# Second layer norm and its transposed copy moved from the Vector engine to the Scalar engine, with new interleave points in the scan pipeline

A Trainium2 kernel in raw Bass, reviewed for correctness before it was run.

## The reference

~~~python
import numpy as np
import jax
import jax.numpy as jnp
def _softmax(x, axis=-1):
    return jax.nn.softmax(x, axis=axis)
def _gelu(x):
    return jax.nn.gelu(x, approximate=True)
def _silu(x):
    return jax.nn.silu(x)
def _sigmoid(x):
    return jax.nn.sigmoid(x)
def _layernorm(x, axis=-1, eps=1e-05):
    m = jnp.mean(x, axis=axis, keepdims=True)
    v = jnp.var(x, axis=axis, keepdims=True)
    return (x - m) / jnp.sqrt(v + eps)
def _scatter_add(tgt, idx, src, axis=0):
    return tgt.at[idx].add(src)
def _segment_sum(src, seg, n):
    return jax.ops.segment_sum(src, seg, n)
kernel_name = 'mk_flamingo_gated_d1_seqx_r8_a998d9'
def setup_inputs(seed: int=0):
    np.random.seed(seed)
    _w = jnp.asarray
    def _rec_inputs():
        import jax
        import jax.numpy as jnp
        _rk = jax.random.key(seed)
        x = 4.136e-05 + 0.9999 * jax.random.normal(jax.random.fold_in(_rk, 1), (4, 256, 256), jnp.float32)
        _lenS = 256 - jax.random.randint(jax.random.fold_in(_rk, 7), (4,), 0, max(1, 256 // 4) + 1, jnp.int32)
        _lenS2 = 256 - jax.random.randint(jax.random.fold_in(_rk, 8), (4,), 0, max(1, 256 // 4) + 1, jnp.int32)
        _ctx_1024P = jax.random.normal(jax.random.fold_in(_rk, 11), (4, 16, 128), jnp.float32)
        _ctx_1024c = jax.random.dirichlet(jax.random.fold_in(_rk, 511), 0.3 * jnp.ones((16,), jnp.float32), (4, 256))
        _ctx_1024t = jnp.einsum('bsk,bkd->bsd', _ctx_1024c, _ctx_1024P)
        _ctx_1024t = _ctx_1024t * jax.lax.rsqrt(jnp.mean(jnp.square(_ctx_1024t)) + 1e-12) * 0.953939
        ctx_1024 = -0.000292821 + 1.00034 * (_ctx_1024t + 0.3 * jax.random.normal(jax.random.fold_in(_rk, 611), (4, 256, 128), jnp.float32))
        _g = jax.random.normal(jax.random.fold_in(_rk, 9001), (2, 1), jnp.float32)
        _g = jnp.sign(_g) * jnp.maximum(jnp.abs(_g), 1.0) + (_g == 0) * 1.0
        g_xattn = _g[0]
        g_ffn = _g[1]
        return (x, ctx_1024, g_xattn, g_ffn)
    x, ctx_1024, g_xattn, g_ffn = _rec_inputs()
    def _L0_xattn_setup():
        import jax, jax.numpy as jnp
        import numpy as np
        import math
        B, L, DM = (2, 256, 128)
        DS, DC, EXP = (16, 4, 2)
        DI = EXP * DM
        DR = math.ceil(DM / 16)
        DT_MIN, DT_MAX, DT_FLOOR = (0.001, 0.1, 0.0001)
        def _ssm_forward(hidden_states, z, in_proj_w, conv_w, conv_b, x_proj_w, dt_proj_w, dt_proj_b, A_log, D):
            b = hidden_states.shape[0]
            x = jnp.einsum('ed,bld->bel', in_proj_w, hidden_states)
            xp = jnp.pad(x, ((0, 0), (0, 0), (DC - 1, 0)))
            xc = jax.lax.conv_general_dilated(xp, conv_w[:, None, :], window_strides=(1,), padding='VALID', dimension_numbers=('NCH', 'OIH', 'NCH'), feature_group_count=DI)
            u = jax.nn.silu(xc + conv_b[None, :, None])
            x_dbl = jnp.einsum('ke,bel->bkl', x_proj_w, u)
            dt_lo = x_dbl[:, :DR]
            Bm = x_dbl[:, DR:DR + DS]
            Cm = x_dbl[:, DR + DS:]
            delta = jax.nn.softplus(jnp.einsum('er,brl->bel', dt_proj_w, dt_lo) + dt_proj_b[None, :, None])
            A = -jnp.exp(A_log)
            def step(state, xs):
                d_t, B_t, C_t, u_t = xs
                dA = jnp.exp(d_t[..., None] * A)
                state = state * dA + (d_t * u_t)[..., None] * B_t[:, None, :]
                y_t = jnp.einsum('ben,bn->be', state, C_t)
                return (state, y_t)
            xs = (jnp.moveaxis(delta, -1, 0), jnp.moveaxis(Bm, -1, 0), jnp.moveaxis(Cm, -1, 0), jnp.moveaxis(u, -1, 0))
            state0 = jnp.zeros((b, DI, DS), delta.dtype)
            _, ys = jax.lax.scan(step, state0, xs)
            y = jnp.moveaxis(ys, 0, -1)
            y = y + D[None, :, None] * u
            y = y * jax.nn.silu(z)
            return jnp.swapaxes(y, 1, 2)
        key = jax.random.key(seed)
        ks = jax.random.split(key, 8)
        hidden_states = jax.random.normal(ks[0], (B, L, DM), jnp.float32)
        z = jax.random.normal(ks[1], (B, DI, L), jnp.float32)
        in_proj_w = jax.random.normal(ks[2], (DI, DM), jnp.float32) * DM ** (-0.5)
        conv_w = jax.random.normal(ks[3], (DI, DC), jnp.float32) * DC ** (-0.5)
        conv_b = jnp.zeros((DI,), jnp.float32)
        x_proj_w = jax.random.normal(ks[4], (DR + 2 * DS, DI), jnp.float32) * DI ** (-0.5)
        dt_std = DR ** (-0.5)
        dt_proj_w = jax.random.uniform(ks[5], (DI, DR), jnp.float32, -dt_std, dt_std)
        dt = jnp.exp(jax.random.uniform(ks[6], (DI,), jnp.float32) * (math.log(DT_MAX) - math.log(DT_MIN)) + math.log(DT_MIN))
        dt = jnp.clip(dt, DT_FLOOR)
        dt_proj_b = dt + jnp.log(-jnp.expm1(-dt))
        A_log = jnp.log(jnp.broadcast_to(jnp.arange(1, DS + 1, dtype=jnp.float32), (DI, DS)))
        D = jnp.ones((DI,), jnp.float32)
        return dict(hidden_states=hidden_states, z=z, in_proj_w=in_proj_w, conv_w=conv_w, conv_b=conv_b, x_proj_w=x_proj_w, dt_proj_w=dt_proj_w, dt_proj_b=dt_proj_b, A_log=A_log, D=D)
    _L0_xattn_all = _L0_xattn_setup()
    _L0_xattn_in = {k: v for k, v in _L0_xattn_all.items() if k in ('in_proj_w', 'conv_w', 'conv_b', 'x_proj_w', 'dt_proj_w', 'dt_proj_b', 'A_log', 'D')}
    del _L0_xattn_all
    def _L0_ffn_setup():
        import jax, jax.numpy as jnp
        import numpy as np
        B, S, D, M, E, K = (4, 256, 256, 512, 8, 2)
        def _routed_moe(x, gate_w, w0, w1, wo):
            T = x.shape[0]
            logits = jnp.einsum('td,de->te', x, gate_w)
            top_logits, top_idx = jax.lax.top_k(logits, K)
            top_w = jax.nn.softmax(top_logits, axis=-1)
            cw = jnp.zeros((T, E), dtype=x.dtype).at[jnp.arange(T)[:, None], top_idx].add(top_w)
            out = jnp.zeros_like(x)
            for e in range(E):
                h = jax.nn.silu(x @ w0[e]) * (x @ w1[e])
                out = out + cw[:, e:e + 1] * (h @ wo[e])
            return out
        key = jax.random.key(seed)
        ks = jax.random.split(key, 5)
        inputs = jax.random.normal(ks[0], (B, S, D), dtype=jnp.float32)
        gate_w = jax.random.normal(ks[1], (D, E), dtype=jnp.float32) * D ** (-0.5)
        w0 = jax.random.normal(ks[2], (E, D, M), dtype=jnp.float32) * D ** (-0.5)
        w1 = jax.random.normal(ks[3], (E, D, M), dtype=jnp.float32) * D ** (-0.5)
        wo = jax.random.normal(ks[4], (E, M, D), dtype=jnp.float32) * M ** (-0.5)
        decoder_segment_ids = jax.random.randint(jax.random.fold_in(key, 1), (B, S), 0, 2).astype(jnp.int32)
        decoder_positions = jnp.tile(jnp.arange(S, dtype=jnp.int32)[None, :], (B, 1))
        return {'inputs': inputs, 'gate_w': gate_w, 'w0': w0, 'w1': w1, 'wo': wo, 'decoder_segment_ids': decoder_segment_ids, 'decoder_positions': decoder_positions}
    _L0_ffn_all = _L0_ffn_setup()
    _L0_ffn_in = {k: v for k, v in _L0_ffn_all.items() if k in ('gate_w', 'w0', 'w1', 'wo', 'decoder_segment_ids', 'decoder_positions')}
    del _L0_ffn_all
    return {'x': x, 'ctx_1024': ctx_1024, 'g_xattn': g_xattn, 'g_ffn': g_ffn, 'L0_xattn_in_proj_w': _L0_xattn_in['in_proj_w'], 'L0_xattn_conv_w': _L0_xattn_in['conv_w'], 'L0_xattn_conv_b': _L0_xattn_in['conv_b'], 'L0_xattn_x_proj_w': _L0_xattn_in['x_proj_w'], 'L0_xattn_dt_proj_w': _L0_xattn_in['dt_proj_w'], 'L0_xattn_dt_proj_b': _L0_xattn_in['dt_proj_b'], 'L0_xattn_A_log': _L0_xattn_in['A_log'], 'L0_xattn_D': _L0_xattn_in['D'], 'L0_ffn_gate_w': _L0_ffn_in['gate_w'], 'L0_ffn_w0': _L0_ffn_in['w0'], 'L0_ffn_w1': _L0_ffn_in['w1'], 'L0_ffn_wo': _L0_ffn_in['wo'], 'L0_ffn_decoder_segment_ids': _L0_ffn_in['decoder_segment_ids'], 'L0_ffn_decoder_positions': _L0_ffn_in['decoder_positions']}
def reference(x, ctx_1024, g_xattn, g_ffn, L0_xattn_in_proj_w, L0_xattn_conv_w, L0_xattn_conv_b, L0_xattn_x_proj_w, L0_xattn_dt_proj_w, L0_xattn_dt_proj_b, L0_xattn_A_log, L0_xattn_D, L0_ffn_gate_w, L0_ffn_w0, L0_ffn_w1, L0_ffn_wo, L0_ffn_decoder_segment_ids, L0_ffn_decoder_positions):
    import jax
    import jax.numpy as jnp
    def _L0_xattn_ref(hidden_states, z, in_proj_w, conv_w, conv_b, x_proj_w, dt_proj_w, dt_proj_b, A_log, D):
        import jax, jax.numpy as jnp
        import numpy as np
        import math
        B, L, DM = (2, 256, 128)
        DS, DC, EXP = (16, 4, 2)
        DI = EXP * DM
        DR = math.ceil(DM / 16)
        DT_MIN, DT_MAX, DT_FLOOR = (0.001, 0.1, 0.0001)
        def _ssm_forward(hidden_states, z, in_proj_w, conv_w, conv_b, x_proj_w, dt_proj_w, dt_proj_b, A_log, D):
            b = hidden_states.shape[0]
            x = jnp.einsum('ed,bld->bel', in_proj_w, hidden_states)
            xp = jnp.pad(x, ((0, 0), (0, 0), (DC - 1, 0)))
            xc = jax.lax.conv_general_dilated(xp, conv_w[:, None, :], window_strides=(1,), padding='VALID', dimension_numbers=('NCH', 'OIH', 'NCH'), feature_group_count=DI)
            u = jax.nn.silu(xc + conv_b[None, :, None])
            x_dbl = jnp.einsum('ke,bel->bkl', x_proj_w, u)
            dt_lo = x_dbl[:, :DR]
            Bm = x_dbl[:, DR:DR + DS]
            Cm = x_dbl[:, DR + DS:]
            delta = jax.nn.softplus(jnp.einsum('er,brl->bel', dt_proj_w, dt_lo) + dt_proj_b[None, :, None])
            A = -jnp.exp(A_log)
            def step(state, xs):
                d_t, B_t, C_t, u_t = xs
                dA = jnp.exp(d_t[..., None] * A)
                state = state * dA + (d_t * u_t)[..., None] * B_t[:, None, :]
                y_t = jnp.einsum('ben,bn->be', state, C_t)
                return (state, y_t)
            xs = (jnp.moveaxis(delta, -1, 0), jnp.moveaxis(Bm, -1, 0), jnp.moveaxis(Cm, -1, 0), jnp.moveaxis(u, -1, 0))
            state0 = jnp.zeros((b, DI, DS), delta.dtype)
            _, ys = jax.lax.scan(step, state0, xs)
            y = jnp.moveaxis(ys, 0, -1)
            y = y + D[None, :, None] * u
            y = y * jax.nn.silu(z)
            return jnp.swapaxes(y, 1, 2)
        return _ssm_forward(hidden_states, z, in_proj_w, conv_w, conv_b, x_proj_w, dt_proj_w, dt_proj_b, A_log, D)
    def _L0_ffn_ref(inputs, gate_w, w0, w1, wo, decoder_segment_ids, decoder_positions):
        import jax, jax.numpy as jnp
        import numpy as np
        B, S, D, M, E, K = (4, 256, 256, 512, 8, 2)
        def _routed_moe(x, gate_w, w0, w1, wo):
            T = x.shape[0]
            logits = jnp.einsum('td,de->te', x, gate_w)
            top_logits, top_idx = jax.lax.top_k(logits, K)
            top_w = jax.nn.softmax(top_logits, axis=-1)
            cw = jnp.zeros((T, E), dtype=x.dtype).at[jnp.arange(T)[:, None], top_idx].add(top_w)
            out = jnp.zeros_like(x)
            for e in range(E):
                h = jax.nn.silu(x @ w0[e]) * (x @ w1[e])
                out = out + cw[:, e:e + 1] * (h @ wo[e])
            return out
        b, s, d = inputs.shape
        x = inputs.reshape(b * s, d)
        out = _routed_moe(x, gate_w, w0, w1, wo)
        return out.reshape(b, s, d)
    x = x + jnp.tanh(g_xattn[0]) * _L0_xattn_ref(ctx_1024, _layernorm(x, axis=-1), L0_xattn_in_proj_w, L0_xattn_conv_w, L0_xattn_conv_b, L0_xattn_x_proj_w, L0_xattn_dt_proj_w, L0_xattn_dt_proj_b, L0_xattn_A_log, L0_xattn_D)
    x = x + jnp.tanh(g_ffn[0]) * _L0_ffn_ref(_layernorm(x, axis=-1), L0_ffn_gate_w, L0_ffn_w0, L0_ffn_w1, L0_ffn_wo, L0_ffn_decoder_segment_ids, L0_ffn_decoder_positions)
    return x
_drawn_inputs = setup_inputs
def setup_inputs(seed=0):
    import zlib
    import numpy as np
    out = dict(_drawn_inputs(seed))
    spreads = {'L0_xattn_conv_b': (0.0, 0.1), 'L0_xattn_D': (1.0, 0.2)}
    factors = {}
    for name, (base, spread) in spreads.items():
        noise = np.random.default_rng([zlib.crc32(name.encode()), seed]).standard_normal(out[name].shape)
        drawn = base * np.exp(spread * noise) if base else spread * noise
        out[name] = jnp.asarray(drawn.astype(out[name].dtype))
    for name, factor in factors.items():
        out[name] = (out[name] * factor).astype(out[name].dtype)
    return out
~~~

## The kernel before

This version passed the check below.

Parts that the change does not touch are left out, as marked.

~~~python
from contextlib import ExitStack
import numpy as np
import concourse.bass as bass
from concourse import mybir
F32 = mybir.dt.float32
F32R = mybir.dt.float32r
I32 = mybir.dt.int32
U32 = mybir.dt.uint32
ALU = mybir.AluOpType
ACT = mybir.ActivationFunctionType
AX_X = mybir.AxisListType.X
P = 128
B, L, DX = 4, 256, 256
DM, DI, DS, DC, DR = 128, 256, 16, 4, 8
E, MH, TOPK = 8, 512, 2
TOK = B * L
NBLK = TOK // P
NQ = 2
QB = B // NQ
QT = QB * L
QBLK = QT // P
CH = P // DS
GRP = 64
NG = DI // GRP
TPG = GRP // CH
TPH = 2 * TPG
SLOTS = (TOK * TOPK - E) // P + E
EPS = 1e-5
PE_POST = (5, 14, 4, 9)
GATE_AT = (20, 36, 52)
RESIDUAL_AT, NORM_AT, XNT_AT, BEST_AT, PLACE_AT = 40, 46, 50, 56, 60
ROOT_AT = 42
LEAD = 4
ACT_UPPER = [(2, 1, 0), (2, 1, 1), (4, 1, 2), (4, 1, 3)] + [(4 * c + 4 + m // 2 * 2, c, m) for c in (2, 3) for m in range(4)]
POOL_LOWER = [(4, (1, 0)), (8, (1, 1)), (12, (2, 0)), (16, (2, 1)), (20, (3, 0)), (24, (3, 1))]
DVE_SPLIT = [(3, 1, 2), (6, 1, 3), (9, 2, None), (13, 3, None), (18, 2, 2), (20, 2, 3), (23, 3, 2), (25, 3, 3)]
UNROLL = 6
POOL_EARLY = 3
ROW = DX + 1
AHEAD = 2
RING = 4
def build(nc, x, ctx_1024, g_xattn, g_ffn, in_proj_w, conv_w, conv_b, x_proj_w, dt_proj_w, dt_proj_b,
          A_log, D, gate_w, w0, w1, wo, out):
    stack = ExitStack()
    with stack:
        def sb(name, shape, dt=F32):
            return stack.enter_context(nc.sbuf_tensor(name, shape, dt))
        def sem(name):
            return stack.enter_context(nc.semaphore(name))
        at_W = -(-nc.sbuf_base // 32) * 32
        W0 = sb("W0", [P, E, 2, MH])
        W1 = sb("W1", [P, E, 2, MH])
        WO = sb("WO", [P, E, 4, DX])
# ... lines 54 to 167 left out
        PD = [stack.enter_context(nc.psum_tensor(f"PD{i}", [P, 512], F32)) for i in range(2)]
        PU = [stack.enter_context(nc.psum_tensor(f"PU{i}", [P, 512], F32)) for i in range(2)]
        PY = stack.enter_context(nc.psum_tensor("PY", [P, 2, QT], F32))
        PZ = [stack.enter_context(nc.psum_tensor(f"PZ{i}", [P, 512], F32)) for i in range(2)]
# ... lines 172 to 177 left out
        CONV = [bank[i] for i in (0, 1)]
        XI = [bank[i] for i in (2, 4)]
        DT = [bank[i][0:DR, :] for i in (5, 1)]
        BC = [[bank[6], bank[0]], [bank[5], bank[6]]]
        DRAW = [bank[i] for i in (3, 7, 2, 4)]
        x_slots = nc.dram_tensor("x_slots", [E * TOK, ROW], F32, kind="Internal").ap()
        y_rows = nc.dram_tensor("y_rows", [TOPK * TOK + P, DX], F32, kind="Internal").ap()
# ... lines 185 to 226 left out
        def lower(eng, c, m, done):
            parts, src, k = part_of(c, m)
            rows, other = slice(GRP * k, GRP * (k + 1)), slice(GRP * (1 - k), GRP * (2 - k))
            eng.wait_ge(hi_ok[c], m + 1)
            eng.tensor_tensor(parts[other, :], src[rows, :], parts[rows, :], ALU.subtract).then_inc(done, 1)
        def delta_and_du(eng, c):
            eng.wait_ge(sp_ln_ok, c + 1)
            eng.wait_ge(base_ok, c + 1)
            eng.tensor_tensor(delta[c], sp_ln[c], sp_rest[c], ALU.add).then_inc(delta_ok[c], 1)
            eng.wait_ge(delta_ok[c], 1)
            eng.tensor_tensor(du[c], delta[c], u[:, c // 2, c % 2, :], ALU.mult).then_inc(du_ok[c], 1)
        @block.sync
        def _(sp):
            sp.dma_start(ctx_sb, ctx_1024.rearrange("b (r p) d -> p (b r) d", p=P)).then_inc(ld["ctx"], 16)
            sp.dma_start(inw, in_proj_w.rearrange("(h p) d -> p h d", p=P)).then_inc(ld["inw"], 16)
            sp.dma_start(convw[:, :, :], conv_w.rearrange("(h p) k -> p h k", p=P)).then_inc(ld["convw"], 16)
            sp.dma_start(xs[:, :, :], x.rearrange("b (r p) d -> p (b r) d", p=P)).then_inc(ld["x"], 16)
            sp.wait_ge(ld["small"], 16 * 7)
            sp.wait_ge(ld["x"], 16)
# ... lines 246 to 278 left out
            for i in range(NBLK):
                sp.wait_ge(comb[1], i + 1)
                sp.dma_start(out[i // 2, (i % 2) * P:(i % 2 + 1) * P, :], xs[:, i, :]).then_inc(stored, 16)
            sp.wait_ge(stored, 16 * NBLK)
        @block.gpsimd
        def _(pool):
# ... lines 285 to 299 left out
            pool.affine_select(out=sum16[:, :, :], in_=sum16[:, :, :], compare_op=ALU.is_ge, fill=0.0, base=0,
                               pattern=[[DS * CH, TPH], [-DS, P]], channel_multiplier=1).then_inc(consts, 1)
            pool.affine_select(out=before[:, :], in_=before[:, :], compare_op=ALU.is_gt, fill=0.0, base=0,
                               pattern=[[1, P]], channel_multiplier=-1).then_inc(consts, 1)
            pool.memset(carry[:, :, 0:1], 0.0).then_inc(consts, 1)
            for tab, pattern in ((iota_e, [[0, QBLK], [1, E]]), (region, [[0, QBLK], [TOK, E]]), (iota_k, [[0, E], [P, NBLK]]),
                                 (iota_s, [[1, SLOTS], [0, E]])):
                pool.iota(tab[:, :, :], pattern=pattern, base=0, channel_multiplier=0,
                          allow_small_or_imprecise_dtypes=True).then_inc(consts, 1)
            pool.iota(iota_8e[:, :], pattern=[[NBLK, E]], base=0, channel_multiplier=0,
                      allow_small_or_imprecise_dtypes=True).then_inc(consts, 1)
            pool.wait_ge(consts, 17)
            pool.affine_select(out=sum16[:, :, :], in_=sum16[:, :, :], compare_op=ALU.is_ge, fill=0.0, base=DS - 1,
                               pattern=[[-DS * CH, TPH], [DS, P]], channel_multiplier=-1).then_inc(consts, 1)
            pool.iota(dest_of[:, :, :], pattern=[[TOK, TOPK], [P, NBLK]], base=0, channel_multiplier=1).then_inc(consts, 1)
            pool.wait_ge(smallT_ps, 1)
# ... lines 316 to 318 left out
            for c in range(2 * NQ):
                pool.wait_ge(relu_ok, c + 1)
                pool.wait_ge(rest_ok, c + 1)
                pool.tensor_tensor(sp_rest[c], sp_relu[c], sp_rest[c], ALU.subtract).then_inc(base_ok, 1)
            pool.wait_ge(base_ok, 2 * NQ)
            for m in range(2):
                lower(pool, 0, m, pool_lo)
                pool.wait_ge(pool_lo, m + 1)
            def times_C(q, at, end):
                pool.wait_ge(bc_ok[q], 2)
                with pool.Fori(0, (end - at) // RING) as t:
                    for i in range(RING):
# ... lines 331 to 333 left out
                        pool.tensor_tensor(hC[:, i % 2, :], states[:, i, :], C_rep[:, q, :],
                                           ALU.mult).then_inc(hc_done, 1)
            at = 0
            for k, (after, (c, m)) in enumerate(POOL_LOWER):
# ... lines 338 to 344 left out
            def split_W1(experts):
                for e in experts:
                    pool.wait_ge(W1_hi_ok, e + 1)
                    pool.tensor_tensor(W1_lo[:, e, :, :].rearrange("p k m -> p (k m)"), W1[:, e, :, :].rearrange("p k m -> p (k m)"),
                                       W1_hi[:, e, :, :].rearrange("p k m -> p (k m)"), ALU.subtract).then_inc(W1_split, 1)
            pool.wait_ge(emptied, 16 * E)
            pool.wait_ge(consts, 19)
            for q in range(NQ):
                if q:
                    split_W1(range(POOL_EARLY))
                pool.wait_ge(xn_ok, (q + 1) * QBLK)
                cut = slice(q * QBLK, (q + 1) * QBLK)
                pool.tensor_copy(row_dest[:, cut, 0], dest_of[:, 0, cut]).then_inc(dest0_ok, 1)
                pool.wait_ge(dest0_ok, q + 1)
                pool.wait_ge(pos_ok, q + 1)
# ... lines 360 to 385 left out
        def _(act):
            for v, vec in enumerate((conv_b, dt_proj_b, D)):
                act.dma_start(vec_rows[2 * v:2 * v + 2, :], vec.rearrange("(h p) -> h p", p=P)).then_inc(ld["small"], 16)
            act.dma_start(xproj_sb[:, :], x_proj_w).then_inc(ld["small"], 16)
            act.dma_start(dtw_sb[:, :, :], dt_proj_w.rearrange("(h p) r -> p h r", p=P)).then_inc(ld["small"], 16)
            act.dma_start(Alog_sb[:, :], A_log.rearrange("(j c) n -> j (c n)", c=CH)).then_inc(ld["small"], 16)
            act.dma_start(gate_sb[:, :, :], gate_w.rearrange("(k p) e -> p k e", p=P)).then_inc(ld["small"], 16)
            for i, gv in enumerate((g_xattn, g_ffn)):
                act.dma_start(gates[:, i:i + 1], gv.rearrange("(a n) -> a n", a=1).to_broadcast((P, 1))).then_inc(ld["gates"], 16)
            act.wait_ge(inwT_ps_ok, 1)
            act.activation(inwT, inwT_ps, ACT.Copy).then_inc(inwT_ok, 1)
            for h in range(2):
                act.wait_ge(tapT_ps, h + 1)
                act.activation(tapwT[:, h, :, :].rearrange("p k e -> p (k e)"), bank[6 + h], ACT.Copy).then_inc(tapT_ok, 1)
            act.wait_ge(ld["gates"], 32)
            act.activation(tg[:, :], gates[:, :], ACT.Tanh).then_inc(tanh_ok, 1)
            act.wait_ge(stats_ok, NBLK * 2 + 1)
            act.activation(std[:, 0, :], vare[:, 0, :], ACT.Sqrt).then_inc(std_ok, 1)
            act.wait_ge(cols_ok, 1)
            def exp_table():
                act.activation(scratch[:, :], tg[0:1, 0:1], ACT.Exp).then_inc(table_ok, 1)
            def silu_u(c):
                q, h = divmod(c, 2)
                if q:
                    act.wait_ge(taps_ok[h], DC)
                else:
                    act.wait_ge(conv_ps, c + 1)
                act.activation(u[:, q, h, :], u[:, q, h, :] if q else CONV[c], ACT.Silu, bias=cols[:, 0, h:h + 1]).then_inc(u_ok, 1)
            def silu_z(i):
                act.activation(zs[:, i, :], xs[:, i, :], ACT.Silu, bias=nmr[:, i:i + 1],
                               scale=rstd[:, 0, i:i + 1]).then_inc(zs_ok, 1)
            act.wait_ge(rstd_ok, 2)
            for i in range(2):
                silu_z(i)
            silu_u(0)
            for i in range(2, 7):
                silu_z(i)
            for c in range(1, 2 * NQ):
                silu_u(c)
            silu_z(7)
            act.wait_ge(Alog_ok, 1)
            act.activation(Aexp[:, :], Aexp[:, :], ACT.Exp).then_inc(Aexp_ok, 1)
            for q in range(NQ):
                for c in (2 * q, 2 * q + 1):
                    act.wait_ge(relu_ok, c + 1)
                    act.activation(sp_exp[c], DRAW[c], ACT.Abs, bias=cols[:, 1, c % 2:c % 2 + 1]).then_inc(abs_ok, 1)
                for c in (2 * q, 2 * q + 1):
                    act.wait_ge(abs_ok, c + 1)
                    act.activation(sp_exp[c], sp_exp[c], ACT.Exp, scale=-1.0).then_inc(sp_exp_ok, 1)
            for c in range(2 * NQ):
                act.wait_ge(sp_exp_ok, c + 1)
                act.activation(sp_ln[c], sp_exp[c], ACT.Ln, bias=1.0).then_inc(sp_ln_ok, 1)
            exp_table()
            act_copy = lambda out, in_: act.activation(out, in_, ACT.Copy)
# ... lines 440 to 443 left out
            act.sem_inc(exp_done, AHEAD)
            def decay(at, end):
                with act.Fori(at // 2, end // 2) as t:
                    for i in range(2):
                        n = 2 * t + i
                        act.wait_ge(d_spread, n + 1)
                        act.wait_ge(scan_done, n + 1)
                        act.activation(dA[:, i, :].rearrange("p (b l) -> p b l", b=QB)[:, :, 1:L],
                                       PD[i][:, :].rearrange("p (b l) -> p b l", b=QB)[:, :, 1:L],
                                       ACT.Exp, scale=Aneg[:, bass.ds(n, 1)]).then_inc(exp_done, 1)
            def root(q):
                act.wait_ge(stats2_ok, (q + 1) * (2 * QBLK + 1))
                act.activation(std[:, 1, q * QBLK:(q + 1) * QBLK], vare[:, 1, q * QBLK:(q + 1) * QBLK], ACT.Sqrt).then_inc(std2_ok, 1)
            at = 0
            for after, c, m in ACT_UPPER:
                if after > at:
                    decay(at, after)
                    at = after
                upper(act, act_copy, c, m)
            decay(at, ROOT_AT)
            root(0)
            act.wait_ge(table_ok, 1)
            exp_table()
            decay(ROOT_AT, NQ * 2 * TPH)
            root(1)
            act.wait_ge(ld["w"], 16 * 3 * E)
            act.wait_ge(turned_ps, NQ * QB)
            for e in range(E):
                if e == E - 1:
                    act.wait_ge(logit_ps, NQ)
                for W, hi, done in ((W1, W1_hi, W1_hi_ok), (W0, W0_hi, W0_hi_ok)):
                    act.activation(hi[:, e, :, :].rearrange("p k m -> p (k m)"), W[:, e, :, :].rearrange("p k m -> p (k m)"),
                                   ACT.Copy).then_inc(done, 1)
            act.wait_ge(gap_ok, 1)
            act.activation(egap[:, :], gap[:, :], ACT.Exp).then_inc(egap_ok, 1)
            act.wait_ge(scattered, 16 * NBLK)
            def xT_out(s, i):
                act.wait_ge(xT_ps, s + 1)
                if not (isinstance(s, int) and s < 2):
                    act.wait_ge(u_ps, s - 1)
                act.activation(xT_hi[i].rearrange("p k t -> p (k t)"), bank[6][:, i * DX:(i + 1) * DX], ACT.Copy).then_inc(xT_ok, 1)
            def silu(s, i):
                act.wait_ge(g_ps, s + 1)
                if not (isinstance(s, int) and s < 2):
                    act.wait_ge(hidT_ps, s - 1)
                act.activation(hid[:, i, :], bank[i][:, :], ACT.Silu).then_inc(silu_ok, 1)
            def y_store(s, i, reused):
                act.wait_ge(y_ps, s + 1)
                if reused is not None:
                    act.wait_ge(y_out[i], reused)
                act.activation(y_tile[i], bank[7][:, i * DX:(i + 1) * DX], ACT.Copy).then_inc(y_sb, 1)
            xT_out(0, 0)
            xT_out(1, 1)
# ... lines 497 to 513 left out
        def _(pe):
# ... lines 515 to 529 left out
            for h in range(2):
                pe.matmul(XI[h].rearrange("p (b l) -> p b l", b=QB), inwT[:, h * P:(h + 1) * P], ctxT[:, QB:, DC - 1:],
                          start=True, stop=True).then_inc(xi_ps, 1)
            pe.wait_ge(ld["small"], 16 * 7)
            for h in range(2):
# ... lines 535 to 550 left out
            def delta_raw(q):
                pe.wait_ge(dt_ok, q + 1)
                for h in range(2):
                    pe.matmul(DRAW[2 * q + h], dtwT[:, h, :], dt_lo[:, q, :], start=True, stop=True).then_inc(draw_ps, 1)
            pe.wait_ge(small_ok, 5)
            pe.wait_ge(u_ok, 2)
# ... lines 557 to 567 left out
            def spread_tile(g, j, n):
                pe.wait_ge(exp_done, n + 1)
                pe.matmul(PD[j % 2][:, :], spread[:, j, :], d_parts[:, bass.ds(g, 1), :].rearrange("p o t -> p (o t)"),
                          start=True, stop=True).then_inc(d_spread, 1)
                pe.wait_ge(dbu_done, n + 1)
                pe.matmul(PU[j % 2][:, :], spread[:, j, :], du_parts[:, bass.ds(g, 1), :].rearrange("p o t -> p (o t)"),
                          start=True, stop=True).then_inc(du_spread, 1)
            def sum_states(h, j, n):
                pe.wait_ge(hc_done, n + 1 + RING)
                pe.matmul(PY[:, bass.ds(h, 1), :].rearrange("p o t -> p (o t)"), sum16[:, j, :], hC[:, j % 2, :],
                          start=(j == 0), stop=(j == TPH - 1)).then_inc(y_done, 1)
            def half(q, it, last=False, hooks={}):
                if q:
                    pe.wait_ge(gz_ok, it - 1)
                for j in range(TPH):
# ... lines 583 to 586 left out
                    if j in hooks:
                        hooks[j]()
            def turn_gz(q):
                pe.wait_ge(gz_ok, 2 * q + 2)
                if q:
                    pe.wait_ge(rank_out, 1)
                for r in range(QB):
# ... lines 594 to 597 left out
                    mm.then_inc(turned_ps, 1)
            def turn_xn(q):
                pe.wait_ge(xn_ok, (q + 1) * QBLK)
                for k in range(2):
                    for r in range(QBLK):
                        mm = pe.transpose(PZ[k][:, r * P:(r + 1) * P], xn[:, q * QBLK + r, k * P:(k + 1) * P], ident[:, :])
                    mm.then_inc(xnT_ps, 1)
            def router(q):
                pe.wait_ge(xnT_ok, 2 * q + 2)
                for r in range(QBLK):
                    for k in range(2):
                        mm = pe.matmul(PZ[1][:, r * E:(r + 1) * E], xnT[:, k, r * P:(r + 1) * P], gate_sb[:, k, :],
                                       start=(k == 0), stop=(k == 1))
                mm.then_inc(logit_ps, 1)
            def ranks(q):
                pe.wait_ge(mask_ok, q + 1)
                m = mask[:, q, :, :].rearrange("p t e -> p (t e)")
                pe.matmul(PZ[0][:, 0:QBLK * E], before[:, :], m, start=True, stop=True)
                pe.matmul(PZ[0][:, 64:64 + QBLK * E], ones[:, :], m, start=True, stop=True).then_inc(rank_ps, 1)
            pe.wait_ge(spread_ok, 1)
            pe.wait_ge(abs_ok, 4)
            pe.wait_ge(bc_ok[0], 2)
            pe.wait_ge(bc_ok[1], 2)
            pe.wait_ge(consts, 18)
            pe.sem_inc(y_done, AHEAD)
            def parts_of(c):
                pe.wait_ge(hi_ok[c], 4)
                pe.wait_ge(pool_lo, 2 * (c + 1))
                pe.wait_ge(dve_lo[c], 2)
            parts_of(0)
            for j in range(LEAD):
                spread_tile(0, j, j)
            due = TPH - LEAD - 1
            half(0, 0, hooks={due: lambda: parts_of(1)})
            half(0, 1, hooks={due: lambda: (parts_of(2), parts_of(3))})
            half(1, 2, hooks={PE_POST[0]: lambda: turn_gz(0), PE_POST[1]: lambda: turn_xn(0)})
            half(1, 3, last=True, hooks={PE_POST[2]: lambda: router(0), PE_POST[3]: lambda: ranks(0)})
            turn_gz(1)
            turn_xn(1)
            router(1)
            ranks(1)
            pe.wait_ge(slots_ok, 1)
            pe.wait_ge(ld["w"], 16 * 3 * E)
            def x_turn(s, i, loaded):
                pe.wait_ge(x_in[i], loaded)
                if not (isinstance(s, int) and s < 1):
                    pe.wait_ge(xT_split, s)
                for k in range(2):
                    mm = pe.transpose(bank[6][:, i * DX + k * P:i * DX + (k + 1) * P], x_tile[i][:, k * P:(k + 1) * P], ident[:, :])
                mm.then_inc(xT_ps, 1)
            def product(hi, lo, dest, i, expert, done):
                terms = [(x, w, k) for x, w in ((xT_hi, hi), (xT_hi, lo), (xT_lo, hi)) for k in range(2)]
                for n, (x, w, k) in enumerate(terms):
                    mm = pe.matmul(dest[i][:, :], x[i][:, k, :], w[:, bass.ds(expert, 1), k, :].rearrange("p o m -> p (o m)"),
                                   start=(n == 0), stop=(n == len(terms) - 1))
                mm.then_inc(done, 1)
            def gate(s, i, expert):
                pe.wait_ge(xT_split, s + 1)
# ... lines 656 to 677 left out
            def expert_of(s):
                return pe.value_load(slot_tab[0:1, 0, bass.ds(s, 1)], min_val=0, max_val=E - 1)
            def step(s, i, loaded, turn=True, nxt=True):
                now = expert_of(s)
                if nxt:
# ... lines 683 to 707 left out
        def _(dve):
# ... lines 709 to 711 left out
            for h in range(2):
                for k in range(DC):
                    dve.tensor_scalar(tapw[:, h, k, :], inw[:, h, :], convw[:, h, k:k + 1], None, ALU.mult).then_inc(tapw_ok, 1)
            for q in range(NQ):
                dve.wait_ge(ctxT_ps, 4 * (q + 1))
                dve.tensor_copy(ctxT[:, q * QB:(q + 1) * QB, DC - 1:], bank[4 + q].rearrange("p (b l) -> p b l", b=QB)).then_inc(ctxT_ok, 1)
            dve.wait_ge(ld["x"], 16)
            for i in range(NBLK):
                dve.bn_stats(stats[:, 0, i, :], xs[:, i, :]).then_inc(stats_ok, 1)
            dve.wait_ge(stats_ok, NBLK)
            for i in range(NBLK):
                dve.bn_aggr(mv[:, 0, i, :], stats[:, 0, i, :]).then_inc(stats_ok, 1)
            dve.wait_ge(stats_ok, 2 * NBLK)
            dve.tensor_scalar(vare[:, 0, :], mv[:, 0, :, 1], EPS, None, ALU.add).then_inc(stats_ok, 1)
            def tap(h, back):
                q_u = u[:, 1, h, :].rearrange("p (b l) -> p b l", b=QB)
                xi = XI[h].rearrange("p (b l) -> p b l", b=QB)
                w = convw[:, h, DC - 1 - back:DC - back]
                if back == 0:
                    dve.wait_ge(xi_ps, h + 1)
                    dve.tensor_scalar(q_u, xi, w, None, ALU.mult).then_inc(taps_ok[h], 1)
                else:
                    dve.wait_ge(taps_ok[h], back)
                    dve.scalar_tensor_tensor(out=q_u[:, :, back:], in0=xi[:, :, 0:L - back], scalar=w, in1=q_u[:, :, back:],
                                             op0=ALU.mult, op1=ALU.add).then_inc(taps_ok[h], 1)
            tap(0, 0)
            tap(1, 0)
            dve.wait_ge(std_ok, 1)
            dve.reciprocal(rstd[:, 0, :], std[:, 0, :]).then_inc(rstd_ok, 1)
            dve.wait_ge(rstd_ok, 1)
            dve.scalar_tensor_tensor(out=nmr[:, :], in0=mv[:, 0, :, 0], scalar=-1.0, in1=rstd[:, 0, :],
                                     op0=ALU.mult, op1=ALU.mult).then_inc(rstd_ok, 1)
            dve.wait_ge(smallT_ps, 1)
            dve.tensor_copy(cols[:, :, :].rearrange("p v h -> p (v h)"), cols_ps).then_inc(cols_ok, 1)
# ... lines 746 to 766 left out
            def rounding(q):
# ... lines 768 to 770 left out
                for c in (2 * q, 2 * q + 1):
                    dve.wait_ge(one_plus, c + 1)
                    dve.scalar_tensor_tensor(out=sp_rest[c], in0=sp_rest[c], scalar=1.0, in1=sp_exp[c],
                                             op0=ALU.subtract, op1=ALU.subtract).then_inc(rest_ok, 1)
            dt_out(0)
            dt_out(1)
# ... lines 777 to 779 left out
            for k in range(NQ):
                dve.tensor_scalar(Aneg[:, k * NG * TPG:(k + 1) * NG * TPG], Aexp[:, :], -1.0, None, ALU.mult).then_inc(Aneg_ok, 1)
            relu(2)
            relu(3)
# ... lines 784 to 796 left out
            def drive(q, j, n):
                dve.wait_ge(du_spread, n + 1)
                dve.wait_ge(hc_done, n + 1)
                dve.tensor_tensor(states[:, j, :], PU[j % 2][:, :], B_rep[:, q, :], ALU.mult).then_inc(dbu_done, 1)
            def scan(j, n):
                dve.wait_ge(exp_done, n + 1 + AHEAD)
                dve.wait_ge(dbu_done, n + 1 + AHEAD)
                dve.tensor_tensor_scan(states[:, j, :], dA[:, j % 2, :], states[:, j, :], 0.0,
                                       ALU.mult, ALU.add).then_inc(scan_done, 1)
            def drive_and_scan(q, j, n):
                if q < NQ:
                    drive(q, (j + 1) % RING, n + 1)
                scan(j, n)
            def tiles_to(q, at, end):
# ... lines 811 to 818 left out
                return end
            def run(q, at, *work):
                for after, do in work:
                    at = tiles_to(q, at, after)
                    do()
                tiles_to(q, at, (q + 1) * 2 * TPH)
            def gated(q, h, it):
                dve.wait_ge(y_done, AHEAD + (it + 1) * TPH)
                if it:
                    dve.wait_ge(gz_ok, it)
                yb = PY[:, bass.ds(h, 1), :].rearrange("p o t -> p (o t)")
                uh = u[:, q, bass.ds(h, 1), :].rearrange("p o t -> p (o t)")
                dve.scalar_tensor_tensor(out=skip[:, :], in0=uh, scalar=cols[:, 2, bass.ds(h, 1)], in1=yb,
                                         op0=ALU.mult, op1=ALU.add).then_inc(skip_ok, 1)
                dve.wait_ge(skip_ok, it + 1)
                zh = zs[:, :, :].rearrange("p (r h) l -> p h r l", h=2)[:, bass.ds(h, 1), 2 * q:2 * q + 2, :].rearrange("p o r l -> p (o r) l")
                dve.tensor_tensor(zh, skip[:, :].rearrange("p (r l) -> p r l", r=QB), zh, ALU.mult).then_inc(gz_ok, 1)
            def residual(q):
                for r in range(QB):
                    b = q * QB + r
                    dve.wait_ge(turned_ps, b + 1)
                    xb = xs[:, 2 * b:2 * b + 2, :].rearrange("p t d -> p (t d)")
                    dve.scalar_tensor_tensor(out=xb, in0=PZ[r][:, :], scalar=tg[:, 0:1], in1=xb,
                                             op0=ALU.mult, op1=ALU.add).then_inc(x2_ok, 1)
                base = q * (2 * QBLK + 1)
                for r in range(QBLK):
                    dve.wait_ge(x2_ok, q * QB + r // 2 + 1)
                    dve.bn_stats(stats[:, 1, q * QBLK + r, :], xs[:, q * QBLK + r, :]).then_inc(stats2_ok, 1)
                for r in range(QBLK):
                    dve.wait_ge(stats2_ok, base + QBLK + r)
                    dve.bn_aggr(mv[:, 1, q * QBLK + r, :], stats[:, 1, q * QBLK + r, :]).then_inc(stats2_ok, 1)
                dve.wait_ge(stats2_ok, base + 2 * QBLK)
                cut = slice(q * QBLK, (q + 1) * QBLK)
                dve.tensor_scalar(vare[:, 1, cut], mv[:, 1, cut, 1], EPS, None, ALU.add).then_inc(stats2_ok, 1)
            def normed(q):
                cut = slice(q * QBLK, (q + 1) * QBLK)
                dve.wait_ge(std2_ok, q + 1)
                dve.reciprocal(rstd[:, 1, cut], std[:, 1, cut]).then_inc(rstd2_ok, 1)
                dve.wait_ge(rstd2_ok, q + 1)
                for r in range(QBLK):
                    i = q * QBLK + r
                    dve.tensor_scalar(xn[:, i, :], xs[:, i, :], mv[:, 1, i, 0:1], rstd[:, 1, i:i + 1],
                                      ALU.subtract, ALU.mult).then_inc(xn_ok, 1)
            def xnT_out(q):
                for k in range(2):
                    dve.wait_ge(xnT_ps, 2 * q + k + 1)
                    dve.tensor_copy(xnT[:, k, :], PZ[k][:, :]).then_inc(xnT_ok, 1)
            steps = [0]
            def link(ins):
                ins.then_inc(route, 1)
                steps[0] += 1
                dve.wait_ge(route, steps[0])
            def best_two(q):
                cut = slice(q * QBLK, (q + 1) * QBLK)
                dve.wait_ge(logit_ps, q + 1)
                link(dve.tensor_copy(logits[:, cut, :].rearrange("p t e -> p (t e)"), PZ[1][:, 0:QBLK * E]))
                for r in range(QBLK):
                    ins = dve.max(top[:, q * QBLK + r, :], logits[:, q * QBLK + r, :])
                    if r < QBLK - 1:
                        ins.then_inc(route, 1)
                        steps[0] += 1
                link(ins)
                for r in range(QBLK):
                    ins = dve.max_index(topi[:, q * QBLK + r, :], top[:, q * QBLK + r, :], logits[:, q * QBLK + r, :])
                    if r < QBLK - 1:
                        ins.then_inc(route, 1)
                        steps[0] += 1
                link(ins)
                link(dve.tensor_copy(topf[:, cut, :], topi[:, cut, 0:TOPK]))
                for k in range(TOPK):
                    ins = dve.tensor_tensor(hot[:, q, k, :, :], iota_e[:, :, :], topf[:, cut, k:k + 1].to_broadcast((P, QBLK, E)), ALU.is_equal)
# ... lines 890 to 906 left out
            def places(q):
                dve.wait_ge(rank_ps, q + 1)
                dve.wait_ge(consts, 18)
                sums = blocksum[:, q, :, :]
                dve.tensor_copy(rank[:, q, :, :].rearrange("p t e -> p (t e)"), PZ[0][:, 0:QBLK * E]).then_inc(rank_out, 1)
                dve.wait_ge(rank_out, 2 * q + 1)
                dve.tensor_copy(sums, PZ[0][:, 64:64 + QBLK * E].rearrange("p (t e) -> p e t", e=E)).then_inc(rank_out, 1)
                dve.wait_ge(rank_out, 2 * q + 2)
                link(dve.tensor_tensor_scan(upto[:, q, :, :].rearrange("p e t -> p (e t)"), carry[:, :, :].rearrange("p e t -> p (e t)"),
                                            sums.rearrange("p e t -> p (e t)"), 0.0, ALU.mult, ALU.add))
                if q == 0:
                    link(dve.tensor_copy(count[:, 0, :], upto[:, 0, :, QBLK - 1]))
                else:
                    link(dve.tensor_tensor(count[:, 1, :], upto[:, 1, :, QBLK - 1], count[:, 0, :], ALU.add))
                link(dve.tensor_tensor(upto[:, q, :, :], upto[:, q, :, :], sums, ALU.subtract))
                link(dve.tensor_tensor(rank[:, q, :, :], rank[:, q, :, :], upto[:, q, :, :].rearrange("p e t -> p t e"), ALU.add))
                if q:
                    link(dve.tensor_tensor(rank[:, q, :, :], rank[:, q, :, :],
                                           count[:, 0, :].rearrange("p (o e) -> p o e", o=1).to_broadcast((P, QBLK, E)), ALU.add))
                rows_of(q, region[:, :, :], pos, pos_ok)
            dve.sem_inc(dbu_done, AHEAD)
            drive(0, 0, 0)
            split_c = [(after, lambda c=c, m=m: delta_and_du(dve, c) if m is None else lower(dve, c, m, dve_lo[c]))
                       for after, c, m in DVE_SPLIT]
            run(0, 0, *sorted([*split_c, (GATE_AT[0], lambda: gated(0, 0, 0))], key=lambda w: w[0]))
            run(1, 2 * TPH, (GATE_AT[1], lambda: gated(0, 1, 1)), (RESIDUAL_AT, lambda: residual(0)), (NORM_AT, lambda: normed(0)),
                (XNT_AT, lambda: xnT_out(0)), (GATE_AT[2], lambda: gated(1, 0, 2)),
                (BEST_AT, lambda: best_two(0)), (PLACE_AT, lambda: places(0)))
            gated(1, 1, 3)
            residual(1)
            normed(1)
            xnT_out(1)
            best_two(1)
            places(1)
            dve.tensor_tensor(gap[:, :], top[:, :, 1], top[:, :, 0], ALU.subtract).then_inc(gap_ok, 1)
            cnt = count[:, 1, :].rearrange("p (e o) -> p e o", o=1).to_broadcast((P, E, NBLK))
            link(dve.tensor_tensor(over[:, :, :], cnt, iota_k[:, :, :], ALU.is_gt))
            link(dve.tensor_reduce(tiles[:, :], over[:, :, :], AX_X, ALU.add))
            link(dve.tensor_tensor_scan(tile_end[:, :], ones[:, 0:E], tiles[:, :], 0.0, ALU.mult, ALU.add))
            link(dve.tensor_tensor(first_slot[:, :], tile_end[:, :], tiles[:, :], ALU.subtract))
            per_slot = lambda v: v[:, :].rearrange("p (o e) -> p o e", o=1).to_broadcast((P, SLOTS, E))
            link(dve.tensor_tensor(ended[:, :, :], iota_s[:, :, :], per_slot(tile_end), ALU.is_ge))
            link(dve.tensor_tensor(begun[:, :, :], iota_s[:, :, :], per_slot(first_slot), ALU.is_ge))
            link(dve.tensor_reduce(slot_f[:, 0, :], ended[:, :, :], AX_X, ALU.add))
            link(dve.tensor_tensor(row_shift[:, :], iota_8e[:, :], first_slot[:, :], ALU.subtract))
            link(dve.tensor_tensor(begun[:, :, :], begun[:, :, :], ended[:, :, :], ALU.subtract))
            link(dve.tensor_tensor(begun[:, :, :], begun[:, :, :], per_slot(row_shift), ALU.mult))
            link(dve.tensor_reduce(slot_f[:, 1, :], begun[:, :, :], AX_X, ALU.add))
            link(dve.tensor_tensor(slot_f[:, 1, :], slot_f[:, 1, :], iota_s[:, :, 0], ALU.add))
            link(dve.tensor_scalar(slot_f[:, 0, :], slot_f[:, 0, :], float(E - 1), None, ALU.min))
            dve.tensor_copy(slot_tab[:, :, :], slot_f[:, :, :]).then_inc(slots_ok, 1)
            dve.wait_ge(egap_ok, 1)
            link(dve.tensor_scalar(eden[:, :], egap[:, :], 1.0, None, ALU.add))
# ... lines 960 to 962 left out
            for e in range(E):
                dve.wait_ge(W0_hi_ok, e + 1)
                dve.tensor_tensor(W0_lo[:, e, :, :].rearrange("p k m -> p (k m)"), W0[:, e, :, :].rearrange("p k m -> p (k m)"),
                                  W0_hi[:, e, :, :].rearrange("p k m -> p (k m)"), ALU.subtract).then_inc(W0_split, 1)
            def split_x(s, i):
                dve.wait_ge(xT_ok, s + 1)
                dve.tensor_tensor(xT_lo[i].rearrange("p k t -> p (k t)"), bank[6][:, i * DX:(i + 1) * DX],
                                  xT_hi[i].rearrange("p k t -> p (k t)"), ALU.subtract).then_inc(xT_split, 1)
            def hidden(s, i):
                dve.wait_ge(silu_ok, s + 1)
                dve.wait_ge(u_ps, s + 1)
                dve.tensor_tensor(hid[:, i, :], bank[2 + i][:, :], hid[:, i, :], ALU.mult).then_inc(hid_ok, 1)
            def turned(s, i, used):
                dve.wait_ge(hidT_ps, s + 1)
# ... lines 977 to 995 left out
            for i in range(NBLK):
                dve.wait_ge(fetched[i // 2], 16 * TOPK)
                for k in range(TOPK):
                    dve.scalar_tensor_tensor(out=xs[:, i, :], in0=got[k][:, i, :], scalar=wts[:, k, i:i + 1],
                                             in1=xs[:, i, :], op0=ALU.mult, op1=ALU.add).then_inc(comb[k], 1)
                    if k == 0:
                        dve.wait_ge(comb[0], i + 1)
INPUTS = ("x", "ctx_1024", "g_xattn", "g_ffn", "L0_xattn_in_proj_w", "L0_xattn_conv_w", "L0_xattn_conv_b",
          "L0_xattn_x_proj_w", "L0_xattn_dt_proj_w", "L0_xattn_dt_proj_b", "L0_xattn_A_log", "L0_xattn_D",
          "L0_ffn_gate_w", "L0_ffn_w0", "L0_ffn_w1", "L0_ffn_wo")
def kernel(**inputs):
# ... lines 1007 to 1010 left out
    for name in INPUTS:
        a = np.ascontiguousarray(inputs[name])
        arrays["in_" + name] = a
        args.append(nc.dram_tensor("in_" + name, a.shape, mybir.dt.from_np(a.dtype), kind="ExternalInput").ap())
    out = nc.dram_tensor("out", (B, L, DX), F32, kind="ExternalOutput").ap()
# ... lines 1016 to 1019 left out
~~~

## The change

The Vector engine is the busy engine during the state scan, so the normalised rows `xn` and the PSUM evacuation `xnT` move to the Scalar engine. The Vector engine keeps only the reciprocal and a small `nmr = -mean * rstd`, and the Scalar engine applies both with one Identity activation per block. The tile numbers at which PE, ACT and DVE take up the first half's normalisation, routing and ranking are respaced to fit the new owners. The arithmetic should be equivalent to the earlier version.

~~~diff
--- before.py
+++ after.py
@@ -25,12 +25,12 @@
 TPG = GRP // CH
 TPH = 2 * TPG
 SLOTS = (TOK * TOPK - E) // P + E
 EPS = 1e-5
-PE_POST = (5, 14, 4, 9)
+PE_POST = (5, 3, 9, 12)
 GATE_AT = (20, 36, 52)
-RESIDUAL_AT, NORM_AT, XNT_AT, BEST_AT, PLACE_AT = 40, 46, 50, 56, 60
-ROOT_AT = 42
+RESIDUAL_AT, RSTD_AT, BEST_AT, PLACE_AT = 40, 46, 58, 62
+ROOT_AT, NORM_AT, XNT_AT = 42, 48, 54
 LEAD = 4
 ACT_UPPER = [(2, 1, 0), (2, 1, 1), (4, 1, 2), (4, 1, 3)] + [(4 * c + 4 + m // 2 * 2, c, m) for c in (2, 3) for m in range(4)]
 POOL_LOWER = [(4, (1, 0)), (8, (1, 1)), (12, (2, 0)), (16, (2, 1)), (20, (3, 0)), (24, (3, 1))]
 DVE_SPLIT = [(3, 1, 2), (6, 1, 3), (9, 2, None), (13, 3, None), (18, 2, 2), (20, 2, 3), (23, 3, 2), (25, 3, 3)]
@@ -403,8 +403,17 @@
             act.activation(std[:, 0, :], vare[:, 0, :], ACT.Sqrt).then_inc(std_ok, 1)
             act.wait_ge(cols_ok, 1)
             def exp_table():
                 act.activation(scratch[:, :], tg[0:1, 0:1], ACT.Exp).then_inc(table_ok, 1)
+            def normed(q):
+                act.wait_ge(rstd2_ok, 2 * q + 2)
+                for i in range(q * QBLK, (q + 1) * QBLK):
+                    act.activation(xn[:, i, :], xs[:, i, :], ACT.Identity, bias=nmr[:, i:i + 1],
+                                   scale=rstd[:, 1, i:i + 1]).then_inc(xn_ok, 1)
+            def xnT_out(q):
+                for k in range(2):
+                    act.wait_ge(xnT_ps, 2 * q + k + 1)
+                    act.activation(xnT[:, k, :], PZ[k][:, :], ACT.Copy).then_inc(xnT_ok, 1)
             def silu_u(c):
                 q, h = divmod(c, 2)
                 if q:
                     act.wait_ge(taps_ok[h], DC)
@@ -463,10 +472,16 @@
             decay(at, ROOT_AT)
             root(0)
             act.wait_ge(table_ok, 1)
             exp_table()
-            decay(ROOT_AT, NQ * 2 * TPH)
+            decay(ROOT_AT, NORM_AT)
+            normed(0)
+            decay(NORM_AT, XNT_AT)
+            xnT_out(0)
+            decay(XNT_AT, NQ * 2 * TPH)
             root(1)
+            normed(1)
+            xnT_out(1)
             act.wait_ge(ld["w"], 16 * 3 * E)
             act.wait_ge(turned_ps, NQ * QB)
             for e in range(E):
                 if e == E - 1:
@@ -629,10 +644,10 @@
                 spread_tile(0, j, j)
             due = TPH - LEAD - 1
             half(0, 0, hooks={due: lambda: parts_of(1)})
             half(0, 1, hooks={due: lambda: (parts_of(2), parts_of(3))})
-            half(1, 2, hooks={PE_POST[0]: lambda: turn_gz(0), PE_POST[1]: lambda: turn_xn(0)})
-            half(1, 3, last=True, hooks={PE_POST[2]: lambda: router(0), PE_POST[3]: lambda: ranks(0)})
+            half(1, 2, hooks={PE_POST[0]: lambda: turn_gz(0)})
+            half(1, 3, last=True, hooks={PE_POST[1]: lambda: turn_xn(0), PE_POST[2]: lambda: router(0), PE_POST[3]: lambda: ranks(0)})
             turn_gz(1)
             turn_xn(1)
             router(1)
             ranks(1)
@@ -853,17 +868,11 @@
             def normed(q):
                 cut = slice(q * QBLK, (q + 1) * QBLK)
                 dve.wait_ge(std2_ok, q + 1)
                 dve.reciprocal(rstd[:, 1, cut], std[:, 1, cut]).then_inc(rstd2_ok, 1)
-                dve.wait_ge(rstd2_ok, q + 1)
-                for r in range(QBLK):
-                    i = q * QBLK + r
-                    dve.tensor_scalar(xn[:, i, :], xs[:, i, :], mv[:, 1, i, 0:1], rstd[:, 1, i:i + 1],
-                                      ALU.subtract, ALU.mult).then_inc(xn_ok, 1)
-            def xnT_out(q):
-                for k in range(2):
-                    dve.wait_ge(xnT_ps, 2 * q + k + 1)
-                    dve.tensor_copy(xnT[:, k, :], PZ[k][:, :]).then_inc(xnT_ok, 1)
+                dve.wait_ge(rstd2_ok, 2 * q + 1)
+                dve.scalar_tensor_tensor(out=nmr[:, cut], in0=mv[:, 1, cut, 0], scalar=-1.0, in1=rstd[:, 1, cut],
+                                         op0=ALU.mult, op1=ALU.mult).then_inc(rstd2_ok, 1)
             steps = [0]
             def link(ins):
                 ins.then_inc(route, 1)
                 steps[0] += 1
@@ -928,15 +937,14 @@
             drive(0, 0, 0)
             split_c = [(after, lambda c=c, m=m: delta_and_du(dve, c) if m is None else lower(dve, c, m, dve_lo[c]))
                        for after, c, m in DVE_SPLIT]
             run(0, 0, *sorted([*split_c, (GATE_AT[0], lambda: gated(0, 0, 0))], key=lambda w: w[0]))
-            run(1, 2 * TPH, (GATE_AT[1], lambda: gated(0, 1, 1)), (RESIDUAL_AT, lambda: residual(0)), (NORM_AT, lambda: normed(0)),
-                (XNT_AT, lambda: xnT_out(0)), (GATE_AT[2], lambda: gated(1, 0, 2)),
+            run(1, 2 * TPH, (GATE_AT[1], lambda: gated(0, 1, 1)), (RESIDUAL_AT, lambda: residual(0)), (RSTD_AT, lambda: normed(0)),
+                (GATE_AT[2], lambda: gated(1, 0, 2)),
                 (BEST_AT, lambda: best_two(0)), (PLACE_AT, lambda: places(0)))
             gated(1, 1, 3)
             residual(1)
             normed(1)
-            xnT_out(1)
             best_two(1)
             places(1)
             dve.tensor_tensor(gap[:, :], top[:, :, 1], top[:, :, 0], ALU.subtract).then_inc(gap_ok, 1)
             cnt = count[:, 1, :].rearrange("p (e o) -> p e o", o=1).to_broadcast((P, E, NBLK))
~~~

## The check

The check is the build for the chip, then a run in the instruction-level simulator with its race detector on. The run must end, and the outputs must be finite and agree with the reference within bounds. The ways it can end:

A. it passes
B. a data race: two accesses to the same memory (SBUF, PSUM or DRAM) that nothing orders, a PSUM bank conflict among them
C. a semaphore race: a wait that different increments can meet, or an increment or clear that is not ordered with a wait and can change what the wait sees
D. deadlock or hang: instructions wait on each other for ever, whether the build finds the cycle, the simulator stops, or the run times out
E. NaN or inf turns up in an output or on the way
F. wrong values: finite, but they differ from the reference by more than the check allows
G. a read of memory that was never written or still holds another tile's data, or an access out of bounds
H. the build refuses the kernel: no space, an operand or instruction that the hardware rules do not allow, or a check of the builder such as low-precision accumulation
I. the chip stops the program with an error

## The review, before the run

**Interleave points (highest risk).** PE, ACT and DVE each stop at fixed tile numbers, so every stop must be reachable from the others' progress. There are 64 tiles (`TPH` = 16, four halves).

PE runs `LEAD` = 4 tiles ahead in spreading. The prologue spreads tiles 0..3, and `due = TPH - LEAD - 1` places `parts_of` just before the spread of the next half's first tile. So iteration n issues spread n+4 and sum n, and then the hook. The loop body itself is not shown, but `due` fits this order.

`spread_tile` holds its PU matmul on `pe.wait_ge(dbu_done, n + 1)`. With the preset `dve.sem_inc(dbu_done, AHEAD)` of 2, spread m needs drive m-2. A hook at tile n therefore needs drive n+2.

On DVE, `drive_and_scan` drives n+1 and then scans n. A stop at X has scans through X-1 and drives through X. A DVE stop that waits for a PE hook at n therefore needs X ≥ n+2.

- Residual: `turn_gz(0)` is at n = 32+5 = 37 and the stop is 40 ≥ 39. Safe.
- `best_two(0)`: `router(0)` moves to j = 9 of the last half, n = 57. The stop is `BEST_AT` = 58, but 59 is needed.
- `places(0)`: `ranks(0)` is at n = 60. No spread remains there, and sum 60 needs scan 60. The stop at 62 has scans through 61. Safe by itself.

The second case in numbers: at n = 57 PE issues spread 61, whose PU matmul waits for `dbu_done` ≥ 62. DVE at 58 has done drives 0..58, which is 59 increments, plus 2, giving 61. DVE then sits in `dve.wait_ge(logit_ps, q + 1)`. Only `router(0)` raises `logit_ps` to 1, and it comes after spread 61 in PE's order. Drive 59 belongs to DVE's next tile, after `best_two(0)`. Neither engine can move.

The old numbers obey the rule throughout: 50 against 46+2, 56 against 52+2, 60 against 57+2.

**ACT stops.** `normed(0)` at 48 waits for `rstd2_ok` ≥ 2, which DVE raises at 46. Of the scans, decay 47 needs only scan 45, so this is safe. `xnT_out(0)` at 54 waits for `turn_xn(0)` at n = 51. That hook follows spread 55, which needs `exp_done` ≥ 56: the preset 2 plus exps 0..53. `decay(NORM_AT, XNT_AT)` supplies exactly the last of those, 48..53. It has no slack, but it is satisfied.

**Semaphore counts.** `rstd2_ok` gets two increments per q. DVE waits 2q+1 before `nmr` and ACT waits 2q+2, so 1, 2, 3, 4 match. `xn_ok` still gets four per q, `xnT_ok` two per q, and their waits are unchanged.

**Data ordering.** ACT reads `xs`, `rstd` and `nmr` after the chain `x2_ok`, `stats2_ok`, `std2_ok`, `rstd2_ok`. The rewrite of `nmr` follows the earlier `silu_z` reads through ACT's later `root(q)` and the DVE wait on `std2_ok`. The second-half write of `xnT` follows `turn_xn(1)`, which PE issues after `router(0)`.

**PSUM.** `xnT_ps` is raised once per bank, so ACT can copy `PZ[0]` while PE transposes into `PZ[1]`. `router` waits for both copies before it writes `PZ[1]`. `turn_gz(1)` waits for `gz_ok` = 4, which follows `places(0)` on DVE. No bank conflict found.

**Second half.** ACT runs `root(1)`, `normed(1)`, `xnT_out(1)` in order before the W splits. DVE no longer evacuates and waits on `logit_ps` = 2. There is no cycle in this part.

**Operands and numerics.** Identity with `[P,1]` scale and bias repeats the `silu_z` form. `x*rstd - mean*rstd` in fp32 differs from the old form only in rounding. The `mv` and `nmr` slices match the first layer norm's in form.

The place that deserves the least trust is `BEST_AT` = 58 against `PE_POST[2]` = 9.

Chances: A 8%, B 3%, C 1%, D 85%, E 0.5%, F 1%, G 0.5%, H 0.5%, I 0.5%.

Forecast: D.

## The result

The version deadlocked.

~~~text
DeadlockException: Deadlock detected!
simulate(): machine quiescent with 54 timeline(s) still parked — deadlock:
  core 0 I-103: parked on SemWait { wait: SyncWait { sync_type: semaphore, id: 196, ant_name: Some("scattered"), wait_mode: sem_ge_imm, wait_value: Some(128), wait_reg: None }, receive_overhead_ns: 0 }
  core 0 I-1676: parked on DeviceAcquire { device: Engine { engine: PE, component: WAIT_STAGE }, role: OTHER, parts: DeviceParts { mask: 65535, mode: 0 } }
  core 0 I-1676: parked on SemWait { wait: SyncWait { sync_type: semaphore, id: 167, ant_name: Some("dbu_done"), wait_mode: sem_ge_imm, wait_value: Some(62), wait_reg: None }, receive_overhead_ns: 29 }
  core 0 I-1678: parked on DeviceAcquire { device: Engine { engine: PE, component: WAIT_STAGE }, role: OTHER, parts: DeviceParts { mask: 65535, mode: 0 } }
  core 0 I-1680: parked on DeviceAcquire { device: Engine { engine: PE, component: WAIT_STAGE }, role: OTHER, parts: DeviceParts { mask: 65535, mode: 0 } }
  core 0 I-1681: parked on DeviceAcquire { device: Engine { engine: PE, component: WAIT_STAGE }, role: OTHER, parts: DeviceParts { mask: 65535, mode: 0 } }
  core 0 I-1682: parked on DeviceAcquire { device: Engine { engine: PE, component: WAIT_STAGE }, role: OTHER, parts: DeviceParts { mask: 65535, mode: 0 } }
  core 0 I-1683: parked on DeviceAcquire { device: Engine { engine: PE, component: WAIT_STAGE }, role: OTHER, parts: DeviceParts { mask: 65535, mode: 0 } }
  core 0 I-1684: parked on DeviceAcquire { device: Engine { engine: PE, component: WAIT_STAGE }, role: OTHER, parts: DeviceParts { mask: 65535, mode: 0 } }
  core 0 I-1685: parked on DeviceAcquire { device: Engine { engine: PE, component: WAIT_STAGE }, role: OTHER, parts: DeviceParts { mask: 65535, mode: 0 } }
  core 0 I-1687: parked on DeviceAcquire { device: Engine { engine: PE, component: ISSUE_QUEUE }, role: OTHER, parts: DeviceParts { mask: 65535, mode: 0 } }
  core 0 I-1687: parked on DeviceAcquire { device: Engine { engine: PE, component: SEQ }, role: OTHER, parts: DeviceParts { mask: 65535, mode: 0 } }
  core 0 I-3468: parked on SemWait { wait: SyncWait { sync_type: semaphore, id: 187, ant_name: Some("logit_ps"), wait_mode: sem_ge_imm, wait_value: Some(1), wait_reg: None }, receive_overhead_ns: 7 }
  core 0 I-3470: parked on DeviceAcquire { device: Engine { engine: DVE, component: WAIT_STAGE }, role: OTHER, parts: DeviceParts { mask: 65535, mode: 0 } }
  core 0 I-3471: parked on DeviceAcquire { device: Engine { engine: DVE, component: WAIT_STAGE }, role: OTHER, parts: DeviceParts { mask: 65535, mode: 0 } }
[cut]
~~~

## The repair

A later version passed the same check. Against the failing version:

~~~diff
--- before.py
+++ after.py
@@ -20,19 +20,19 @@
 QT = QB * L
 QBLK = QT // P
 CH = P // DS
 GRP = 64
 NG = DI // GRP
 TPG = GRP // CH
 TPH = 2 * TPG
 SLOTS = (TOK * TOPK - E) // P + E
 EPS = 1e-5
-PE_POST = (5, 3, 9, 12)
+PE_POST = (5, 3, 8, 12)
 GATE_AT = (20, 36, 52)
 RESIDUAL_AT, RSTD_AT, BEST_AT, PLACE_AT = 40, 46, 58, 62
 ROOT_AT, NORM_AT, XNT_AT = 42, 48, 54
 LEAD = 4
 ACT_UPPER = [(2, 1, 0), (2, 1, 1), (4, 1, 2), (4, 1, 3)] + [(4 * c + 4 + m // 2 * 2, c, m) for c in (2, 3) for m in range(4)]
 POOL_LOWER = [(4, (1, 0)), (8, (1, 1)), (12, (2, 0)), (16, (2, 1)), (20, (3, 0)), (24, (3, 1))]
 DVE_SPLIT = [(3, 1, 2), (6, 1, 3), (9, 2, None), (13, 3, None), (18, 2, 2), (20, 2, 3), (23, 3, 2), (25, 3, 3)]
 UNROLL = 6
 POOL_EARLY = 3
~~~

## Why

**The two stops.** The change set `PE_POST = (5, 3, 9, 12)` and `BEST_AT` to 58. The first places `router(0)` at j = 9 of the last half, which is tile 48 + 9 = 57. The second makes DVE stop before tile 58 and run `best_two(0)`. Together these close a cycle.

**PE, in code order.** PE spreads `LEAD` = 4 tiles ahead of the tile it sums. On the way through tile 57 it issues the spread of tile 61, and only then runs the hook `router(0)`. In `spread_tile` the PU matmul is held by `pe.wait_ge(dbu_done, n + 1)`. For n = 61 that is 62, the value in the tool's line for `dbu_done`. The increment of `logit_ps` is on the last matmul of `router(0)`, after this wait.

**DVE, in code order.** `drive(0, 0, 0)` comes first. After that each `drive_and_scan` drives tile n+1 and scans tile n. At the stop before tile 58 the drives done are 0..58, which is 59 increments. The preset `dve.sem_inc(dbu_done, AHEAD)` adds 2, giving 61. `best_two(0)` then runs `dve.wait_ge(logit_ps, q + 1)`, which is the parked `logit_ps` wait for 1. Drive 59, the increment that would bring `dbu_done` to 62, comes after `best_two(0)`.

So PE needs drive 59 before it can reach the router. DVE needs the router before it can issue drive 59. `dbu_done` stays at 61 and `logit_ps` at 0. The PE entries on `WAIT_STAGE`, `ISSUE_QUEUE` and `SEQ`, and the DVE entries on `WAIT_STAGE`, are queued behind these two waits. The wait on `scattered` for 128 (16 × `NBLK`) is downstream, since the scatter needs routing that never happened.

**The general bound.** Spread n+4 needs drive n+2. As long as tile n+4 exists (n ≤ 59), a DVE stop at X that waits for a PE hook at tile n can therefore be passed only if X ≥ n + 2. The earlier version kept this: router at 52 with the stop at 56, and ranks at 57 with the stop at 60. The failing version has 57 and 58.

**The repair.** The one changed line is `PE_POST = (5, 3, 8, 12)`, which moves `router(0)` to tile 56. Ahead of it now stands the spread of tile 60, which needs `dbu_done` ≥ 61. DVE has raised exactly 61 when it parks at 58. PE passes and runs the router, `logit_ps` reaches 1, DVE goes on, and drive 59 releases spread 61.

This is a cure, because the order of instructions no longer contains the cycle. It has no slack: a hook one tile later fails again. By the same bound, `BEST_AT` = 59 with the router left at 57 should also clear this pair (not run).

**What has nothing to do with it.** The Identity activation for `xn`, the Copy for `xnT`, the `nmr` computation and the doubled count on `rstd2_ok` are the same in the failing and the repaired version. So are `RSTD_AT`, `NORM_AT`, `XNT_AT`, the hook at j = 3 and the `ranks(0)` hook at j = 12. The repaired version passed the check with all of them as written.

**What is not settled.** The body of the loop in `half` and the body of `tiles_to` are left out above. That a DVE stop at X has drives through X is read from `drive_and_scan` and agrees with the parked waits. That spread n+4 precedes the hook at n is inferred from `LEAD`, from `due` and from PE being parked on 62 with `logit_ps` still unmet. The repair by a single tile agrees with it. The printed lines do not show which engine holds I-103.

## On a chip

The fault would hang a chip as well, because both waits are in the program and neither engine's later increment can be reached; this rests on the code. The Trainium skill, page "Debugging Trainium Hangs", lists an unsatisfiable set of semaphore waits as a cause of kernel hangs, which end in an execution timeout. No chip run is shown.

## The review in hindsight

The review was right in letter and in place. The deciding step was to turn the look-ahead into a bound, "A hook at tile n therefore needs drive n+2", and then to go through the DVE stops that wait for a PE hook. The bound comes from three printed items, `LEAD` = 4, the wait `pe.wait_ge(dbu_done, n + 1)` and the preset of `AHEAD`, together with the inferred order of spread before hook.

With real numbers it predicted that PE waits for 62 while `dbu_done` stands at 61 and DVE sits on `logit_ps`. The tool printed the 62 and the `logit_ps` wait for 1.

Two further steps made the finding firm. It checked the earlier numbers against the same bound and found that they obey it. It also stated that the loop body is not shown and gave `due` as the reason for the assumed order. It singled out `BEST_AT` = 58 against `PE_POST[2]` = 9, and the repair changes the latter. The stop it called satisfied with no slack, `xnT_out(0)` at 54, is unchanged in the version that passed.

## What to carry to other kernels

When work is moved between engines and the interleave points of a software pipeline are respaced, derive for each pair of stops how far the producer runs ahead, and check the consumer's stop against it with the presets counted in. An engine that issues ahead can meet the waits of a later tile before it reaches the hook at the current one, so a stop one tile later than its hook may still be too early. Check each pair separately: here the other moved stops held, and one pair was short by a single tile.
